# A change to a kernel

A Trainium2 kernel in raw Bass. Each change is traced through the code before it is run; then its result is given, and at the end why.

## The inputs

The reference program's inputs, by name, type and shape:

~~~text
x: float32 [16, 224, 512]
ctx_1024: float32 [16, 750, 512]
ctxb_2048x32: float32 [16, 750, 32]
g_xattn: float32 [1]
g_ffn: float32 [1]
L0_xattn_Wq: float32 [512, 512]
L0_xattn_bq: float32 [512]
L0_xattn_Wk: float32 [512, 512]
L0_xattn_bk: float32 [512]
L0_xattn_Wv: float32 [512, 512]
L0_xattn_bv: float32 [512]
L0_xattn_Wo: float32 [512, 512]
L0_xattn_bo: float32 [512]
L0_ffn_router_w: float32 [512, 16]
L0_ffn_wg_r: float32 [16, 512, 128]
L0_ffn_wu_r: float32 [16, 512, 128]
L0_ffn_wd_r: float32 [16, 128, 512]
L0_ffn_wg_s: float32 [2, 512, 256]
L0_ffn_wu_s: float32 [2, 512, 256]
L0_ffn_wd_s: float32 [2, 256, 512]
~~~

## The kernel

This version passes the check below. Parts that the changes do not touch are left out, as marked.

~~~python
from contextlib import ExitStack
import concourse.bass as bass
from concourse import mybir
F32 = mybir.dt.float32
F32R = mybir.dt.float32r
I32 = mybir.dt.int32
U32 = mybir.dt.uint32
ACT = mybir.ActivationFunctionType
ALU = mybir.AluOpType
AX = mybir.AxisListType
P = 128
B, L, D = 16, 224, 512
S, NF = 750, 32
H, DH = 16, 32
DC = D // P
HC = H // DC
QT, QW = 2, L // 2
KT, KW = 6, S // 6
T = B * L
EPS = 1e-5
THRESHOLD = 0.1
GATE_LOW = 0.1
SCORE_SCALE = float(DH) ** -0.5
HALF_N = (512, S - 512)
# ... lines 25 to 32 stand in the diff
        return i - sum(j < i for j in (*YT, LOGITS))
    return n * ITEMS + i - 3
SPLITS = 10
RESULT_HEADS = (2, 3)
LOGIT_HEAD = 4
ATTEND_HEADS = (5, 9, 13)
VALUE_HEADS = (0, 1, 2, 3, 4)
XT_HEAD = 5
SPLIT_HEADS = (6, 7, 8, 10, 11, 12, 13, 14, 15)
def attention_phase(nc, x, ctx_t, ctxb, g_xattn, wq, bq, wk, bk, wv, bv, wo, bo, router_w,
                    x1, xn_rows, xn_cols, logits):
    q_dram = nc.dram_tensor("q_parts", (B, DC, HC, 2, DH, L), F32, kind="Internal").ap()
    energy_dram = nc.dram_tensor("energy", (B, S), F32, kind="Internal").ap()
    gate_dram = nc.dram_tensor("gate", (B, S), F32, kind="Internal").ap()
    es = ExitStack()
    with es:
# ... lines 49 to 54 left out
        wq_sb = sb("wq_sb", [P, DC, D])
        wo_sb = sb("wo_sb", [P, DC, D])
        wk_hi = sb("wk_hi", [P, DC, D], F32R)
        wk_lo = sb("wk_lo", [P, DC, D], F32R)
        wv_hi = sb("wv_hi", [P, DC, D], F32R)
        wv_lo = sb("wv_lo", [P, DC, D], F32R)
        ctx_raw = sb("ctx_raw", [P, 2, S])
# ... lines 62 to 70 left out
        v_sb = sb("v_sb", [P, KT, D])
        probs = sb("probs", [P, 2, QT, S])
        probs_t = sb("probs_t", [P, HC, KT, L])
        x_in = sb("x_in", [QW, QT, D])
        x_res = sb("x_res", [QW, QT, D])
# ... lines 76 to 82 left out
        bo_t = sb("bo_t", [P, D])
# ... lines 84 to 117 left out
        bo_ready = sem("bo_ready")
        dve_chain = sem("dve_chain")
        raw_in = [sem(f"raw_in{r}") for r in range(2)]
        x_loaded = sem("x_loaded")
        gate_loaded = sem("gate_loaded")
        res_loaded = sem("res_loaded")
# ... lines 124 to 132 left out
        ctx_lo_done = sem("ctx_lo_done")
# ... lines 134 to 137 left out
        proj_read = sem("proj_read")
# ... lines 139 to 148 left out
        pv_done = sem("pv_done")
        normed = sem("normed")
        out_done = sem("out_done")
        res_ready = sem("res_ready")
        res_done = sem("res_done")
        PRE = {"exped": 1, "flipped": 4, "pv_done": 1, "normed": 1, "rec_x_done": 1,
               "proj_read": 1, "lo_done": 1, "res_done": 2, "x1_stored": 16, "logits_stored": 16}
        K_SET, Q_SET = 16 * 4 * HC, 16 * 2
        def by_vector(h, p):
            return p == 1
        ACT_CHUNK, DVE_CHUNK = 2 * HC, HC
        def copied_before(h, p, vector):
            return sum(by_vector(i, j) == vector for i in range(h + 1) for j in range(3) if (i, j) <= (h, p))
        TABS = 16 * 10
        NORM_LINKS = 6
# ... lines 164 to 169 stand in the diff
            sp.dma_start(flat_t[0:B * KT, 0:KW * NF],
                         ctxb.rearrange("b (c t) f -> (b c) (t f)", c=KT)).then_inc(ctxb_in, 16)
            sp.dma_start(v_sb[:, 0:DC, :], wk.rearrange("(c p) n -> p c n", p=P)).then_inc(tabs_in, 16)
# ... lines 173 to 181 stand in the diff
            def load_gate(n):
                sp.dma_start(gate_b[:, :], gate_dram[bass.ds(n, 1), :].broadcast_to([P, S])).then_inc(gate_loaded, 16)
            def store_q(n):
                sp.wait_ge(lo_done, PRE["lo_done"] + n * SPLITS + 2)
                for c in range(DC):
# ... lines 187 to 199 stand in the diff
                ring = c % 2
                split = at_batch(PRE["lo_done"] + 4 + 2 * c, SPLITS, n)
                stored = at_batch(16 * 2 * DC, 16 * 2 * DC, n)
                if heads_done is not None:
                    for t in range(QT):
                        sp.wait_ge(scored[t], heads_done)
                sp.wait_ge(lo_done, split)
                sp.wait_ge(q_stored, stored)
                for j in range(HC):
                    for row in range(4):
                        k_sb = k_hi if row < 2 else k_lo
                        sp.dma_start(k_stack[row * DH:(row + 1) * DH, ring * HC + j, :].bitcast(F32),
                                     k_sb[j * DH:(j + 1) * DH, c, :].bitcast(F32)).then_inc(k_stacked[ring], 16)
                for rep in range(2):
# ... lines 214 to 221 stand in the diff
            sp.dma_start(wo_sb[:, :, :], wo.rearrange("(c p) n -> p c n", p=P)).then_inc(tabs_in, 16)
            sp.dma_start(rw_sb[:, :, :], router_w.rearrange("(c p) e -> p c e", p=P)).then_inc(tabs_in, 16)
            sp.dma_start(bq_col[:, :], bq).then_inc(tabs_in, 16)
            sp.dma_start(bk_col[:, :], bk).then_inc(tabs_in, 16)
            sp.dma_start(bv_col[:, :], bv).then_inc(tabs_in, 16)
            sp.dma_start(bo_t[:, :], bo.rearrange("(a n) -> a n", a=1).broadcast_to([P, D])).then_inc(tabs_in, 16)
            sp.dma_start(g_col[:, :], g_xattn.rearrange("(a n) -> a n", a=1).broadcast_to([P, 1])).then_inc(tabs_in, 16)
            sp.wait_ge(dve_chain, 1)
            sp.dma_start(energy_dram.rearrange("b (c t) -> (b c) t", c=KT),
                         xn_t[0:B * KT, 0, 0:KW]).then_inc(energy_out, 16)
            sp.wait_ge(energy_out, 16)
# ... lines 233 to 239 stand in the diff
            load_gate(0)
            store_q(0)
            stack(0, 0)
            stack(0, 1)
            def batch(b, first, last):
                n = b + 1
                if not last:
                    sp.wait_ge(proj_done, item(b, XT1) + 1)
# ... lines 248 to 266 stand in the diff
                    for c in range(2):
                        stack(n, c, at_batch((c + 3) * HC, H, b))
                sp.wait_ge(res_done, PRE["res_done"] + b * QT + QT)
                sp.dma_start(x1[bass.ds(b * L, L), :].rearrange("(t p) d -> p t d", p=QW), x_res[:, :, :])\
                    .then_inc(x1_stored, 16)
            batch(0, True, False)
            with sp.Fori(1, B - 1) as b:
# ... lines 274 to 280 stand in the diff
            sp.wait_ge(logits_stored, PRE["logits_stored"] + B * 16)
        @block.gpsimd
        def _(pool):
            pool.memset(ident[:, :], 0.0).then_inc(consts, 1)
            pool.memset(minus_half[:, :], -0.5).then_inc(consts, 1)
            pool.memset(zero[:, :], 0.0).then_inc(consts, 1)
            pool.wait_ge(consts, 3)
            pool.affine_select(out=ident[:, :], in_=ident[:, :], compare_op=ALU.not_equal, fill=1.0,
                               base=0, pattern=[[-1, P]], channel_multiplier=1).then_inc(consts, 1)
            pool.wait_ge(consts, 4)
            def remainder(lo, full, hi):
                return nc.gpsimd.tensor_tensor(lo, full, hi.bitcast(F32), ALU.subtract)
            def norm_power(p):
                pool.wait_ge(var_ready, p + 1)
                nc.gpsimd.tensor_tensor(rstd0[:, :], var_eps[:, :], minus_half[0:QW, :], ALU.pow).then_inc(rstd0_ready, 1)
            def ctx_remainder(n, d):
                pool.wait_ge(ctx_hi_done, n * DC + d + 1)
                remainder(ctx_lo[:, d, :], ctx_raw[:, d % 2, :], ctx_hi[:, d, :]).then_inc(ctx_lo_done, 1)
# ... lines 299 to 307 left out
            def spread_reciprocals(b, c):
                pool.wait_ge(rec_done, b * DC + c + 1)
                pool.wait_ge(pv_done, PRE["pv_done"] + b * DC + c)
                nc.gpsimd.tensor_tensor(rec_x[:, :, :].rearrange("p t (h w) -> p (t h) w", w=DH),
                                        rec[:, :, :].rearrange("p t h -> p (t h)").unsqueeze(2).broadcast_to([QW, QT * HC, DH]),
                                        zero[0:QW, :].unsqueeze(2).broadcast_to([QW, QT * HC, DH]), ALU.add)\
                    .then_inc(rec_x_done, 1)
            pool.wait_ge(tabs_in, TABS)
            for i, (lo, tmp, hi) in enumerate(((wk_lo, v_sb[:, 0:DC, :], wk_hi), (wv_lo, wv_tmp, wv_hi))):
                pool.wait_ge(w_hi, i + 1)
                remainder(lo[:, :, :], tmp, hi[:, :, :]).then_inc(w_lo, 1)
            norm_power(0)
            for d in range(DC):
                ctx_remainder(0, d)
            for i in range(SPLITS):
                split_remainder(0, i)
            def batch(b, first, last):
                n = b + 1
                if not first:
# ... lines 327 to 336 stand in the diff
                        ctx_remainder(n, d)
                    split_remainder(n, 0)
                    split_remainder(n, 1)
                spread_reciprocals(b, 1)
                if not last:
# ... lines 342 to 347 stand in the diff
                spread_reciprocals(b, 3)
                if not last:
                    split_remainder(n, SPLITS - 1)
            batch(0, True, False)
            with pool.Fori(1, B - 1) as b:
                batch(b, False, False)
            batch(B - 1, False, True)
            norm_power(2 * B - 1)
        @block.scalar
        def _(act):
            act.wait_ge(tabs_in, TABS)
            act.activation(tanh_g[:, :], g_col[:, :], ACT.Tanh).then_inc(tanh_ready, 1)
            def exponentials(b, h):
                for t in range(QT):
                    act.wait_ge(maxed[t], b * H + h + 1)
                    act.wait_ge(flipped, PRE["flipped"] + b * 3 * H + 3 * (h - 1))
                    act.activation(probs[0:QW, h % 2, t, :], score[t][0:QW, 0:S], ACT.Exp,
                                   bias=neg_max[:, h % 2, t:t + 1], accum_out=row_sum[:, t, h:h + 1]).then_inc(exped[t], 1)
            def copy_flipped(b, h, pieces=range(3)):
                for p in pieces:
                    if not by_vector(h, p):
                        act.wait_ge(flipped, PRE["flipped"] + b * 3 * H + 3 * h + p + 1)
                        act.activation(probs_t[0:KW, h % HC, 2 * p:2 * p + 2, :].rearrange("k a q -> k (a q)"),
                                       flip[(3 * h + p) % 2][0:KW, 0:2 * L], ACT.Relu).then_inc(copied_act, 1)
            def copy_values(n, kt):
                act.wait_ge(proj_done, item(n, VALUES[kt]) + 1)
                act.activation(v_sb[0:KW, kt, :], proj[0:KW, :], ACT.Copy).then_inc(proj_read, 1)
            def split_high(n, i, first):
                act.wait_ge(proj_read, PRE["proj_read"] + item(n, Q0 + i) + 1)
# ... lines 377 to 382 left out
                    c, half = divmod(i - 2, 2)
                    at, w = half * HALF_K[0], HALF_K[half]
                    if not first:
                        act.wait_ge(k_stacked[c % 2], K_SET * (2 * n + c // 2 - 1))
                    act.activation(k_hi[:, c, at:at + w], fresh[:, 0:w], ACT.Copy).then_inc(hi_done, 1)
            for i in range(SPLITS):
                split_high(0, i, True)
            copy_values(0, 0)
            exponentials(0, 0)
            def batch(b, last):
                n = b + 1
                for h in range(H):
                    if h in ATTEND_HEADS:
                        exponentials(b, h)
                        copy_flipped(b, h - 1)
# ... lines 398 to 406 stand in the diff
                if not last:
                    split_high(n, SPLITS - 1, False)
                    exponentials(n, 0)
                    copy_values(n, 0)
            batch(0, False)
            with act.Fori(1, B - 1) as b:
                batch(b, False)
            batch(B - 1, True)
        @block.vector
        def _(dve):
            links = [0]
            def link(ins, base=0):
                links[0] += 1
                ins.then_inc(dve_chain, 1)
                dve.wait_ge(dve_chain, base + links[0])
            free = {"exped": exped, "flipped": [flipped], "pv_done": [pv_done], "normed": [normed],
                    "rec_x_done": [rec_x_done], "proj_read": [proj_read], "lo_done": [lo_done],
                    "res_done": [res_done], "x1_stored": [x1_stored], "logits_stored": [logits_stored]}
            given = [(s, PRE[name]) for name, sems in free.items() for s in sems]
# ... lines 426 to 428 left out
            link(nc.vector.tensor_reduce(xn_t[0:B * KT, 0, 0:KW],
                                         flat_t[0:B * KT, 0:KW * NF].rearrange("p (t f) -> p t f", f=NF),
                                         axis=AX.X, op=ALU.add, apply_absolute_value=True))
# ... lines 432 to 434 left out
            def norm_statistics(rows, p, base):
# ... lines 436 to 440 left out
                nc.vector.tensor_scalar(var_eps[:, :], moments[:, :, 1], EPS, None, ALU.add).then_inc(var_ready, 1)
            def norm_factor(p, base):
# ... lines 443 to 445 left out
                link(nc.vector.tensor_scalar(newton[:, :], newton[:, :], -0.5, 1.5, ALU.mult, ALU.add), base)
                link(nc.vector.tensor_tensor(rstd[:, :], rstd0[:, :], newton[:, :], ALU.mult), base)
            def normalize(rows, done):
                for t in range(QT):
                    nc.vector.tensor_scalar(rows[:, t, :], rows[:, t, :], moments[:, t, 0:1], rstd[:, t:t + 1],
                                            ALU.subtract, ALU.mult).then_inc(done, 1)
# ... lines 452 to 457 left out
            def result_statistics(m, p, base):
                dve.wait_ge(res_done, PRE["res_done"] + m * QT + QT)
                norm_statistics(x_res, p, base)
            def normalize_result(m, p, base):
                norm_factor(p, base)
                dve.wait_ge(x1_stored, PRE["x1_stored"] + m * 16 + 16)
                normalize(x_res, xn2_ready)
            def copy_result(k, t):
                dve.wait_ge(proj_done, k + 1)
                nc.vector.tensor_copy(out_t[:, :, t * QW:(t + 1) * QW],
                                      proj[:, 0:DC * QW].rearrange("p (c q) -> p c q", c=DC)).then_inc(proj_read, 1)
            def copy_logits(k, m):
                dve.wait_ge(proj_done, k + 1)
                dve.wait_ge(logits_stored, PRE["logits_stored"] + m * 16)
                nc.vector.tensor_copy(logit_sb[:, :, :].rearrange("p t e -> p (t e)"), proj[0:QW, 0:QT * E_R])\
                    .then_inc(proj_read, 1)
            def ctx_high(n, d, first):
                ring = d % 2
                dve.wait_ge(raw_in[ring], 16 * (2 * n + d // 2 + 1))
                if not first:
                    dve.wait_ge(proj_done, item(n, 0))
                nc.vector.tensor_copy(ctx_hi[:, d, :], ctx_raw[:, ring, :]).then_inc(ctx_hi_done, 1)
            def copy_xt(n, t):
                dve.wait_ge(proj_done, item(n, XT0 + t) + 1)
                nc.vector.tensor_copy(xn_t[:, :, t * QW:(t + 1) * QW],
                                      proj[:, 0:DC * QW].rearrange("p (c q) -> p c q", c=DC)).then_inc(proj_read, 1)
            def read_split(n, i):
                dve.wait_ge(proj_done, item(n, Q0 + i) + 1)
                dve.wait_ge(lo_done, PRE["lo_done"] + n * SPLITS + i)
                if i < 2:
                    for k in range(2):
                        c = 2 * i + k
                        ins = nc.vector.tensor_scalar(fresh[:, k * L:(k + 1) * L], proj[:, k * L:(k + 1) * L],
                                                      bq_col[:, c:c + 1], None, ALU.add)
                    ins.then_inc(proj_read, 1)
                else:
                    c, half = divmod(i - 2, 2)
                    at, w = half * HALF_K[0], HALF_K[half]
                    if i == 2:
                        dve.wait_ge(gate_loaded, n * 16 + 16)
                    nc.vector.scalar_tensor_tensor(fresh[:, 0:w], proj[:, 0:w], bk_col[:, c:c + 1],
                                                   gate_b[:, at:at + w], ALU.add, ALU.mult).then_inc(proj_read, 1)
# ... lines 500 to 504 left out
            def copy_flipped(b, h):
                for p in range(3):
                    if by_vector(h, p):
                        dve.wait_ge(flipped, PRE["flipped"] + b * 3 * H + 3 * h + p + 1)
                        nc.vector.tensor_scalar(probs_t[0:KW, h % HC, 2 * p:2 * p + 2, :].rearrange("k a q -> k (a q)"),
                                                flip[(3 * h + p) % 2][0:KW, 0:2 * L], 0.0, None, ALU.max)\
                            .then_inc(copied_dve, 1)
            def reciprocals(b, c, base):
                for t in range(QT):
                    dve.wait_ge(exped[t], PRE["exped"] + b * H + (c + 1) * HC)
                dve.wait_ge(rec_x_done, PRE["rec_x_done"] + b * DC + c)
                link(nc.vector.reciprocal(rec[:, :, :], row_sum[:, :, c * HC:(c + 1) * HC]), base)
                nc.vector.tensor_scalar(rec[:, :, :], rec[:, :, :], 0.0, None, ALU.max).then_inc(rec_done, 1)
            def normalize_output(b, c, first, base):
                dve.wait_ge(pv_done, PRE["pv_done"] + b * DC + c + 1)
# ... lines 520 to 526 left out
            link(nc.vector.tensor_scalar(e_max[:, :], e_max[:, :], 1.0 / NF, 1e-8, ALU.mult, ALU.add))
# ... lines 528 to 530 left out
            nc.vector.tensor_scalar(gate_b[0:B, :], gate_b[0:B, :], GATE_LOW, SCORE_SCALE, ALU.add, ALU.mult)\
                .then_inc(gate_ready, 1)
            normalize_input(0, 0)
            for d in range(DC):
                ctx_high(0, d, True)
            dve.wait_ge(bvwo_done, 1)
            dve.wait_ge(tanh_ready, 1)
            link(nc.vector.tensor_tensor(bo_t[:, :], pv[:, :], bo_t[:, :], ALU.add))
            nc.vector.tensor_scalar(bo_t[:, :], bo_t[:, :], tanh_g[:, :], None, ALU.mult).then_inc(bo_ready, 1)
            for t in range(QT):
                copy_xt(0, t)
            for i in range(SPLITS):
                read_split(0, i)
            maxima(0, 0)
            setup_links = links[0]
            def batch(b, first, last):
                n = b + 1
                base = setup_links if first else setup_links + b * BATCH_LINKS - NORM_LINKS
                links[0] = 0
                for h in range(H):
                    if h and h % HC == 0:
# ... lines 552 to 564 stand in the diff
                        copy_flipped(b, h - 1)
                    if h == 0 and not first:
                        result_statistics(b - 1, 2 * b, base)
                    if h == 1 and not first:
                        normalize_result(b - 1, 2 * b, base)
                    if not last:
                        if h == 2:
                            input_statistics(n, 2 * b + 1, base)
                        if h == 3:
# ... lines 574 to 587 stand in the diff
                    read_split(n, SPLITS - 1)
                normalize_output(b, DC - 1, first, base)
                if not last:
                    maxima(n, 0)
                dve.wait_ge(res_ready, b + 1)
                for t in range(QT):
                    dve.wait_ge(out_done, b * QT + t + 1)
                    nc.vector.scalar_tensor_tensor(x_res[:, t, :], flip[t][0:QW, :], tanh_g[0:QW, :], x_res[:, t, :],
                                                   ALU.mult, ALU.add).then_inc(res_done, 1)
                return links[0]
            batch(0, True, False)
            with dve.Fori(1, B - 1) as b:
                assert batch(b, False, False) == BATCH_LINKS
            batch(B - 1, False, True)
            base = setup_links + B * BATCH_LINKS - 2 * NORM_LINKS
# ... lines 603 to 605 left out
            for t in range(QT):
                copy_result(item(B, 0) + t, t)
            copy_logits(item(B, 0) + QT, B - 1)
        @block.tensor
        def _(pe):
            pe.wait_ge(consts, 4)
            pe.wait_ge(tabs_in, TABS)
            for c in range(DC):
                ins = nc.tensor.matmul(pv[:, :], bv_col[:, c:c + 1].broadcast_to([P, P]), wo_sb[:, c, :],
                                       start=(c == 0), stop=(c == DC - 1))
            ins.then_inc(bvwo_done, 1)
            def take_proj(k):
                pe.wait_ge(proj_read, PRE["proj_read"] + k)
            def transpose_x(n, t):
                take_proj(item(n, XT0 + t))
# ... lines 621 to 625 left out
            def transpose_result(k, m, t):
                take_proj(k)
                pe.wait_ge(xn2_ready, m * QT + t + 1)
                for c in range(DC):
                    ins = nc.tensor.transpose(proj[:, c * QW:(c + 1) * QW], x_res[:, t, c * P:(c + 1) * P],
                                              ident[0:QW, 0:QW])
                ins.then_inc(proj_done, 1)
            def route(k):
                take_proj(k)
                for t in range(QT):
                    for c in range(DC):
                        ins = nc.tensor.matmul(proj[0:QW, t * E_R:(t + 1) * E_R], out_t[:, c, t * QW:(t + 1) * QW],
                                               rw_sb[:, c, :], start=(c == 0), stop=(c == DC - 1))
                ins.then_inc(proj_done, 1)
            def project_q(n, i):
                take_proj(item(n, Q0 + i))
# ... lines 642 to 647 left out
            def project_k(n, i):
                c, half = divmod(i, 2)
                at, w = half * HALF_K[0], HALF_K[half]
                take_proj(item(n, K0 + i))
                if i == 0:
                    pe.wait_ge(ctx_lo_done, n * DC + DC)
# ... lines 654 to 663 left out
            def project_v(n, kt):
                take_proj(item(n, VALUES[kt]))
# ... lines 666 to 670 left out
            def scores(b, h):
# ... lines 672 to 676 left out
                for t in range(QT):
                    pe.wait_ge(exped[t], PRE["exped"] + b * H + h)
# ... lines 679 to 684 left out
            def wait_copied(b, h, p):
                vector = by_vector(h, p)
                done, each = (copied_dve, DVE_CHUNK) if vector else (copied_act, ACT_CHUNK)
                pe.wait_ge(done, b * DC * each + copied_before(h, p, vector))
            def flip_probs(b, h, pieces):
                if pieces[0] == 0:
                    for t in range(QT):
                        pe.wait_ge(exped[t], PRE["exped"] + b * H + h + 1)
                for p in pieces:
                    g = 3 * h + p
                    if g < 2:
                        pe.wait_ge(res_done, PRE["res_done"] + (b - 1) * QT + g + 1)
# ... lines 697 to 704 left out
            def attend(b, c):
                pe.wait_ge(normed, PRE["normed"] + b * DC + c)
                pe.wait_ge(rec_x_done, PRE["rec_x_done"] + b * DC + c + 1)
# ... lines 708 to 710 left out
                if c == 0:
                    pe.wait_ge(proj_read, PRE["proj_read"] + item(b, ITEMS))
# ... lines 713 to 721 left out
            def project_out(b, t):
                pe.wait_ge(normed, PRE["normed"] + b * DC + DC)
                for c in range(DC):
                    ins = nc.tensor.matmul(flip[t][0:QW, :], out_t[:, c, t * QW:(t + 1) * QW], wo_sb[:, c, :],
                                           start=(c == 0), stop=(c == DC - 1))
                ins.then_inc(out_done, 1)
            for t in range(QT):
                transpose_x(0, t)
            for i in range(2):
                project_q(0, i)
            pe.wait_ge(w_lo, 2)
            for i in range(2 * DC):
                project_k(0, i)
            project_v(0, 0)
            scores(0, 0)
            def batch(b, first, last):
                n = b + 1
                for h in range(H):
                    if h:
# ... lines 741 to 751 stand in the diff
                    if h in VALUE_HEADS:
                        project_v(b, h + 1)
                    elif not last:
                        if h == XT_HEAD:
                            transpose_x(n, 1)
                        elif h in SPLIT_HEADS:
# ... lines 758 to 763 stand in the diff
                flip_probs(b, H - 1, (1, 2))
                attend(b, DC - 1)
                if not last:
                    scores(n, 0)
                    project_v(n, 0)
                for t in range(QT):
                    project_out(b, t)
            batch(0, True, False)
            with pe.Fori(1, B - 1) as b:
                batch(b, False, False)
            batch(B - 1, False, True)
            for t in range(QT):
                transpose_result(item(B, 0) + t, B - 1, t)
            route(item(B, 0) + QT)
TOP, MID = 2, 128
# ... lines 779 to 787 left out
def experts_phase(nc, x1, xn_rows, xn_cols, logits, g_ffn, w_gu, w_d, ws_gu, ws_d, out):
    y_slots = nc.dram_tensor("y_slots", (SLOT_TILES * P, D), F32, kind="Internal").ap()
    outer = ExitStack()
    with outer:
        def sb(name, shape, dt=F32):
            return outer.enter_context(nc.sbuf_tensor(name, shape, dt))
        shared = {
            "gu_hi": sb("sgu_hi", [P, DC, 2 * MID_S], F32R), "gu_lo": sb("sgu_lo", [P, DC, 2 * MID_S], F32R),
            "d_hi": sb("sd_hi", [P, DC, D], F32R), "d_lo": sb("sd_lo", [P, DC, D], F32R),
# ... lines 797 to 801 left out
        with inner:
# ... lines 803 to 805 left out
            d_sb = sbi("d_sb", [P, E_R, D])
# ... lines 807 to 815 left out
def assign_slots(nc, logits, g_ffn, w_gu, w_d, ws_gu, ws_d, shared, gu_sb, d_sb, ident2, routed_in,
                 tanh_g2, weight, slot_i, slot_token, tile_expert, prev_expert):
    es = ExitStack()
    with es:
# ... lines 820 to 829 left out
        sd_raw = sb("sd_raw", [P, DC, D])
        before = sb("before", [QW, P])
# ... lines 832 to 873 left out
        def _(sp):
            sp.dma_start(logit[:, :, :], logits).then_inc(logits_in, 16)
            sp.dma_start(g_col2[:, :], g_ffn.rearrange("(a n) -> a n", a=1).broadcast_to([P, 1])).then_inc(gate_in, 16)
# ... lines 877 to 918 left out
        def _(dve):
# ... lines 920 to 924 left out
            def by_expert(ap):
                return ap.unsqueeze(2).broadcast_to([QW, NTK, E_R])
            def by_token(ap):
                return ap.unsqueeze(1).broadcast_to([QW, NTK, E_R])
# ... lines 929 to 932 left out
            link(nc.vector.tensor_reduce(top[:, :], probs2[:, :, :], axis=AX.X, op=ALU.add))
# ... lines 934 to 936 left out
            for k in range(TOP):
# ... lines 938 to 942 left out
                if k == 0:
                    link(nc.vector.scalar_tensor_tensor(probs2[:, :, :], picked[:, 0, :, :], -2.0, probs2[:, :, :],
                                                        ALU.mult, ALU.add))
            nc.vector.tensor_tensor(any_pick[:, :, :], picked[:, 0, :, :], picked[:, 1, :, :], ALU.add)\
                .then_inc(picks_ready, 1)
            link(nc.vector.tensor_tensor(denom[:, :], top_p[:, 0, :], top_p[:, 1, :], ALU.add))
            link(nc.vector.tensor_scalar(denom[:, :], denom[:, :], 1e-9, None, ALU.add))
            link(nc.vector.reciprocal(denom[:, :], denom[:, :]))
            link(nc.vector.tensor_tensor(weight[:, :, :], top_p[:, :, :],
                                         denom[:, :].unsqueeze(1).broadcast_to([QW, TOP, NTK]), ALU.mult))
# ... lines 953 to 957 left out
            while shift < NTK:
                link(nc.vector.tensor_tensor(run_t[1 - at][:, PAD_T:, :], run_t[at][:, PAD_T:, :],
                                             run_t[at][:, PAD_T - shift:PAD_T + NTK - shift, :], ALU.add))
# ... lines 961 to 965 left out
            link(nc.vector.tensor_tensor(full, count.unsqueeze(2).broadcast_to([P, E_R, MAX_TILES]),
                                         fill[:, :].unsqueeze(1).broadcast_to([P, E_R, MAX_TILES]), ALU.is_gt))
            link(nc.vector.tensor_reduce(run_e[0][:, PAD_E:], full, axis=AX.X, op=ALU.add))
            at, shift = 0, 1
            while shift < E_R:
                link(nc.vector.tensor_tensor(run_e[1 - at][:, PAD_E:], run_e[at][:, PAD_E:],
                                             run_e[at][:, PAD_E - shift:PAD_E + E_R - shift], ALU.add))
# ... lines 973 to 976 left out
            link(nc.vector.tensor_tensor(slot_e[:, :, :], earlier[0:QW, :].rearrange("p (t e) -> p t e", e=E_R),
                                         tiles_before, ALU.add))
            link(nc.vector.scalar_tensor_tensor(slot_e[:, :, :], by_token(starts), float(P), slot_e[:, :, :],
                                                ALU.mult, ALU.add))
            for k in range(TOP):
                link(nc.vector.tensor_tensor(key[:, :, :], picked[:, k, :, :], slot_e[:, :, :], ALU.mult))
                link(nc.vector.tensor_reduce(slot_f[:, k, :], key[:, :, :], axis=AX.X, op=ALU.add))
# ... lines 984 to 989 left out
            link(nc.vector.tensor_tensor(passed, ends.unsqueeze(1).broadcast_to([P, SLOT_TILES, E_R]),
                                         tile_iota[:, :].unsqueeze(2).broadcast_to([P, SLOT_TILES, E_R]), ALU.is_le))
            link(nc.vector.tensor_reduce(expert_f[:, :], passed, axis=AX.X, op=ALU.add))
# ... lines 993 to 996 left out
            for n in range(CHUNKS):
# ... lines 998 to 1001 left out
                def against(ap, width):
                    return ap.unsqueeze(2).broadcast_to([QW, CHUNK, width])
                nc.vector.tensor_tensor(row_hot[0:QW, ring, :, :], slot_iota[:, :].unsqueeze(1).broadcast_to([QW, CHUNK, P]),
                                        against(part_f[:, 0, k, t:t + CHUNK], P), ALU.is_equal).then_inc(hot_ready, 1)
                link(nc.vector.tensor_tensor(tile_hot[:, ring, :, :],
                                             tile_iota[0:QW, :].unsqueeze(1).broadcast_to([QW, CHUNK, SLOT_TILES]),
# ... lines 1008 to 1025 left out
def routed_experts(nc, xn_rows, y_slots, gu_sb, d_sb, ident2, slot_token, tile_expert, prev_expert, routed_in):
    es = ExitStack()
    with es:
# ... lines 1029 to 1036 left out
        xg = sb("xg", [P, ASTEP, D])
# ... lines 1038 to 1041 left out
        y_sb = sb("y_sb", [P, ASTEP, D])
# ... lines 1043 to 1067 left out
        def _(pool):
            pool.memset(spare[:, :], 0.0).then_inc(spare_set, 1)
            pool.wait_ge(spare_set, 1)
            def take_waits(n):
                nc.gpsimd.tensor_tensor(spare[:, n:n + 1], spare[:, 7:8], spare[:, 7:8], ALU.add).then_inc(spare_set, 1)
            def step(i, first, last):
# ... lines 1074 to 1078 left out
                nc.gpsimd.tensor_copy(gather_at[:, :], slot_token[:, bass.ds(i * ASTEP, ASTEP)]).then_inc(index_ready, 1)
# ... lines 1080 to 1082 left out
                for k in range(ASTEP):
# ... lines 1084 to 1086 left out
                    nc.gpsimd.indirect_dma_start(xg[:, k, :], None, xn_rows,
                                                 bass.IndirectOffsetOnAxis(ap=gather_at[:, k:k + 1], axis=0))\
# ... lines 1089 to 1093 left out
        def _(sp):
            with sp.Fori(0, STEPS) as i:
                for k in range(ASTEP):
                    sp.wait_ge(y_copied, i * ASTEP + k + 1)
                    sp.dma_start(y_slots[bass.ds((i * ASTEP + k) * P, P), :], y_sb[:, k, :]).then_inc(y_stored[k], 16)
# ... lines 1099 to 1101 left out
        def _(act):
# ... lines 1103 to 1107 left out
            def step(i, first, last):
# ... lines 1109 to 1118 left out
                if last:
# ... lines 1120 to 1126 left out
        def _(dve):
# ... lines 1128 to 1138 left out
            def step(i, first, last):
                for k in range(ASTEP):
# ... lines 1141 to 1143 left out
                    if not (last and k == ASTEP - 1):
# ... lines 1145 to 1154 left out
        def _(pe):
# ... lines 1156 to 1167 left out
            def gate_up(q, k, expert, chunks):
                for c in chunks:
                    ins = nc.tensor.matmul(gu_ps[k % 2][:, 0:GATE_UP], xg_t[:, k % 2, c, :],
                                           gu_sb[:, bass.ds(expert, 1), c, :].rearrange("p a m -> p (a m)"),
# ... lines 1172 to 1174 left out
            def down(q, k, expert, early):
# ... lines 1176 to 1178 left out
                nc.tensor.matmul(y_bank[k % 2][:, :], hid_t2[:, k % 2, :],
                                 d_sb[:, bass.ds(expert, 1), :].rearrange("p a n -> p (a n)"),
                                 start=True, stop=True).then_inc(y_done2, 1)
            def expert_of(table, q):
                return pe.value_load(table[0:1, bass.ds(q, 1)], min_val=0, max_val=E_R - 1)
            def step(i, first, last):
                expert = expert_of(tile_expert, i * ASTEP)
                for k in range(ASTEP):
# ... lines 1187 to 1199 left out
                    elif not last:
# ... lines 1201 to 1204 left out
                if last:
# ... lines 1206 to 1210 left out
def shared_and_combine(nc, x1, xn_cols, y_slots, shared, tanh_g2, weight, slot_i, out):
    es = ExitStack()
    with es:
# ... lines 1214 to 1227 left out
        total = sb("total", [QW, GT, D])
        routed = sb("routed", [QW, GT, TOP, D])
# ... lines 1230 to 1258 left out
        def _(sp):
            def load_cols(g):
                for k in range(BATCHES):
                    sp.dma_start(xc[:, :, k * L:(k + 1) * L],
                                 xn_cols[bass.ds(g * BATCHES + k, 1), :, :, :].rearrange("a p c q -> p (a c) q"))\
                        .then_inc(xc_in, 16)
            def load_total(g):
                sp.dma_start(total[:, :, :], x1[bass.ds(g * GTOK, GTOK), :].rearrange("(t p) d -> p t d", p=QW))\
# ... lines 1267 to 1269 left out
            def step(g, last):
                if not last:
                    sp.wait_ge(xc_ready, g + 1)
                    load_cols(g + 1)
                for t in range(GT):
                    sp.wait_ge(combined, PRE4["combined"] + GT * g + t + 1)
                    sp.dma_start(out[bass.ds(g * GTOK + t * QW, QW), :], total[:, t, :]).then_inc(out_stored, 16)
                if not last:
# ... lines 1278 to 1282 left out
        def _(pool):
            pool.memset(spare2[:, :], 0.0).then_inc(spare_set2, 1)
            pool.wait_ge(spare_set2, 1)
            def take_waits(n):
                nc.gpsimd.tensor_tensor(spare2[:, n:n + 1], spare2[:, 7:8], spare2[:, 7:8], ALU.add).then_inc(spare_set2, 1)
            def step(g, first):
# ... lines 1289 to 1293 left out
                nc.gpsimd.tensor_copy(gather_at2[:, :, :], slot_i[:, :, bass.ds(g * GT, GT)]).then_inc(index_ready2, 1)
# ... lines 1295 to 1297 left out
                for t in range(GT):
# ... lines 1299 to 1301 left out
                    for k in range(TOP):
                        nc.gpsimd.indirect_dma_start(routed[:, t, k, :], None, y_slots,
                                                     bass.IndirectOffsetOnAxis(ap=gather_at2[:, k, t:t + 1], axis=0))\
# ... lines 1305 to 1309 left out
        def _(act):
            def step(g, last):
# ... lines 1312 to 1317 left out
        def _(dve):
# ... lines 1319 to 1333 left out
            def step(g, last):
# ... lines 1335 to 1346 left out
                if not last:
                    split_cols(g + 1, base)
                for t in range(GT):
# ... lines 1350 to 1352 left out
                    nc.vector.scalar_tensor_tensor(total[:, t, :], down_bank[t][0:QW, :], tanh_g2[0:QW, :], total[:, t, :],
                                                   ALU.mult, ALU.add).then_inc(bank_read, 1)
                    dve.wait_ge(bank_read, PRE4["bank_read"] + GT * g + t + 1)
                    dve.wait_ge(routed_got[t], 32 * g + 32)
                    for k in range(TOP):
                        ins = nc.vector.scalar_tensor_tensor(total[:, t, :], routed[:, t, k, :],
                                                             weight[:, k, bass.ds(g * GT + t, 1)], total[:, t, :],
                                                             ALU.mult, ALU.add)
# ... lines 1361 to 1369 left out
        def _(pe):
            def step(g, last):
                pe.wait_ge(xc_ready, g + 1)
                for j in range(SC):
                    pe.wait_ge(hid_done3, PRE4["hid_done3"] + SC * g + j - 1)
                    for bank, done, at in ((gate_bank, gate_done2, j * P), (up_bank, up_done2, MID_S + j * P)):
# ... lines 1376 to 1380 left out
                        ins.then_inc(done, 1)
# ... lines 1382 to 1392 left out
def kernel(**inputs):
# ... lines 1394 to 1397 left out
    laid = {
        "x": a["x"],
        "ctx_t": a["ctx_1024"].transpose(0, 2, 1).reshape(B, DC, P, S).transpose(0, 2, 1, 3),
# ... lines 1401 to 1413 left out
        "ws_d": a["L0_ffn_wd_s"].reshape(MID_S, D),
# ... lines 1415 to 1420 left out
    out = nc.dram_tensor("out", (T, D), F32, kind="ExternalOutput").ap()
    program(nc, out=out, **dram)
    result = run(nc, [arrays], core_ids=[0])
    return result.results[0]["out"].reshape(B, L, D)
def program(nc, x, ctx_t, ctxb, g_xattn, wq, bq, wk, bk, wv, bv, wo, bo,
            g_ffn, router_w, w_gu, w_d, ws_gu, ws_d, out):
    x1 = nc.dram_tensor("x1", (T, D), F32, kind="Internal").ap()
    xn_rows = nc.dram_tensor("xn_rows", (T, D), F32, kind="Internal").ap()
    xn_cols = nc.dram_tensor("xn_cols", (B, P, DC, L), F32, kind="Internal").ap()
    logits = nc.dram_tensor("logits", (QW, B * QT, E_R), F32, kind="Internal").ap()
    attention_phase(nc, x, ctx_t, ctxb, g_xattn, wq, bq, wk, bk, wv, bv, wo, bo, router_w, x1, xn_rows, xn_cols, logits)
    experts_phase(nc, x1, xn_rows, xn_cols, logits, g_ffn, w_gu, w_d, ws_gu, ws_d, out)
~~~

## The check

Each version is built for the chip and then run in the instruction-level simulator with its race detector on. The run must end, and the outputs must be finite and agree with the reference within bounds. A version can fail by a data race, a semaphore race, a deadlock, NaN or inf, wrong values, a read of memory that it has not written, or a refusal by the build. The simulator fills memory that was never written with NaN and refuses most reads of bytes that still belong to an earlier tile.

## Change 1, to the kernel above

~~~diff
--- before.py
+++ after.py
@@ -25,8 +25,8 @@
 HALF_K = (376, S - 376)
 E_R = 16
 XT0, XT1, Q0, Q1, K0 = 0, 1, 2, 3, 4
-VALUES = (12, 13, 14, 16, 18, 20)
-YT, LOGITS = (15, 17), 19
+VALUES = (12, 13, 14, 15, 17, 19)
+YT, LOGITS = (16, 18), 20
 ITEMS = 21
 def item(n, i):
     if isinstance(n, int) and n == 0:
@@ -164,6 +164,9 @@
         BATCH_LINKS = 2 * NORM_LINKS + 2 * DC
         flat_t = probs_t[:, :, :, :].rearrange("p a b c -> p (a b c)")
         wv_tmp = probs[:, :, :, :].rearrange("p a b c -> p (a b c)")[:, 0:DC * D].rearrange("p (c n) -> p c n", c=DC)
+        def load_raw(queue, n, d):
+            queue.dma_start(ctx_raw[:, d % 2, :],
+                            ctx_t[bass.ds(n, 1), :, d, :].rearrange("a p s -> p (a s)")).then_inc(raw_in[d % 2], 16)
         block = es.enter_context(nc.Block())
         @block.sync
         def _(sp):
@@ -173,9 +176,6 @@
             def at_batch(first, each, n):
                 value = first + each * n
                 return value if isinstance(n, int) else sp.snap(sp.to_reg(value))
-            def load_raw(n, d):
-                sp.dma_start(ctx_raw[:, d % 2, :],
-                             ctx_t[bass.ds(n, 1), :, d, :].rearrange("a p s -> p (a s)")).then_inc(raw_in[d % 2], 16)
             def load_x(n):
                 sp.dma_start(x_in[:, :, :],
                              x[bass.ds(n, 1), :, :].rearrange("a (t p) d -> p (a t) d", p=QW)).then_inc(x_loaded, 16)
@@ -187,13 +187,14 @@
                     for part, q_sb in enumerate((q_hi, q_lo)):
                         sp.dma_start(q_dram[bass.ds(n, 1), c, :, part, :, :].rearrange("a j p q -> (a j) p q"),
                                      q_sb[:, c, :].bitcast(F32)).then_inc(q_stored, 16)
-            def store_normalized(m, cols_read, logits_read):
+            def store_normalized(m, cols_read):
                 sp.wait_ge(xn2_ready, m * QT + QT)
                 sp.dma_start(xn_rows[bass.ds(m * L, L), :].rearrange("(t p) d -> p t d", p=QW), x_res[:, :, :])\
                     .then_inc(rows_stored, 16)
                 sp.wait_ge(proj_read, cols_read)
                 sp.dma_start(xn_cols[bass.ds(m, 1), :, :, :].rearrange("a p c q -> p (a c) q"), out_t[:, :, :])\
                     .then_inc(cols_stored, 16)
+            def store_logits(m, logits_read):
                 sp.wait_ge(proj_read, logits_read)
                 sp.dma_start(logits[:, bass.ds(m * QT, QT), :], logit_sb[:, :, :]).then_inc(logits_stored, 16)
             def stack(n, c, heads_done=None):
@@ -214,8 +215,8 @@
                     sp.dma_start(q_stack[rep * 64:(rep + 1) * 64, ring * HC:(ring + 1) * HC, :].bitcast(F32),
                                  q_dram[bass.ds(n, 1), c, :, :, :, :].rearrange("a j w p q -> (a w p) j q"))\
                         .then_inc(q_stacked[ring], 16)
-            load_raw(0, 0)
-            load_raw(0, 1)
+            load_raw(sp, 0, 0)
+            load_raw(sp, 0, 1)
             load_x(0)
             sp.dma_start(wv_tmp, wv.rearrange("(c p) n -> p c n", p=P)).then_inc(tabs_in, 16)
             sp.dma_start(wq_sb[:, :, :], wq.rearrange("(c p) n -> p c n", p=P)).then_inc(tabs_in, 16)
@@ -233,7 +234,7 @@
             sp.dma_start(gate_b[0:B, :], energy_dram).then_inc(energy_in, 16)
             for d in (2, 3):
                 sp.wait_ge(ctx_lo_done, d - 1)
-                load_raw(0, d)
+                load_raw(sp, 0, d)
             sp.wait_ge(gate_ready, 1)
             sp.dma_start(gate_dram, gate_b[0:B, :]).then_inc(gate_out, 16)
             sp.wait_ge(gate_out, 16)
@@ -248,19 +249,17 @@
                     load_x(n)
                     for d in (0, 1):
                         sp.wait_ge(ctx_lo_done, b * DC + d + 3)
-                        load_raw(n, d)
+                        load_raw(sp, n, d)
                     sp.wait_ge(proj_read, PRE["proj_read"] + item(b, VALUES[0]))
                     load_gate(n)
                 if not first:
-                    store_normalized(b - 1, PRE["proj_read"] + item(b, YT[1]) + 1, PRE["proj_read"] + item(b, LOGITS) + 1)
+                    store_normalized(b - 1, PRE["proj_read"] + item(b, YT[1]) + 1)
                     sp.wait_ge(rows_stored, b * 16)
                 sp.dma_start(x_res[:, :, :], x[bass.ds(b, 1), :, :].rearrange("a (t p) d -> p (a t) d", p=QW))\
                     .then_inc(res_loaded, 16)
                 stack(b, 2, at_batch(HC, H, b))
-                if not last:
-                    for d in (2, 3):
-                        sp.wait_ge(ctx_lo_done, n * DC + d - 1)
-                        load_raw(n, d)
+                if not first:
+                    store_logits(b - 1, PRE["proj_read"] + item(b, LOGITS) + 1)
                 stack(b, 3, at_batch(2 * HC, H, b))
                 if not last:
                     store_q(n)
@@ -274,7 +273,8 @@
                 batch(b, False, False)
             batch(B - 1, False, True)
             done = PRE["proj_read"] + item(B, 0)
-            store_normalized(B - 1, done + QT, done + QT + 1)
+            store_normalized(B - 1, done + QT)
+            store_logits(B - 1, done + QT + 1)
             sp.wait_ge(x1_stored, PRE["x1_stored"] + B * 16)
             sp.wait_ge(rows_stored, B * 16)
             sp.wait_ge(cols_stored, B * 16)
@@ -327,10 +327,6 @@
                     norm_power(2 * b)
                 if not last:
                     norm_power(2 * b + 1)
-                pool.wait_ge(res_loaded, b * 16 + 16)
-                pool.wait_ge(bo_ready, 1)
-                nc.gpsimd.tensor_tensor(x_res[:, :, :], x_res[:, :, :],
-                                        bo_t[0:QW, :].unsqueeze(1).broadcast_to([QW, QT, D]), ALU.add).then_inc(res_ready, 1)
                 spread_reciprocals(b, 0)
                 if not last:
                     for d in range(DC):
@@ -342,6 +338,10 @@
                     for i in range(2, 5):
                         split_remainder(n, i)
                 spread_reciprocals(b, 2)
+                pool.wait_ge(res_loaded, b * 16 + 16)
+                pool.wait_ge(bo_ready, 1)
+                nc.gpsimd.tensor_tensor(x_res[:, :, :], x_res[:, :, :],
+                                        bo_t[0:QW, :].unsqueeze(1).broadcast_to([QW, QT, D]), ALU.add).then_inc(res_ready, 1)
                 if not last:
                     for i in range(5, SPLITS - 1):
                         split_remainder(n, i)
@@ -398,9 +398,14 @@
                     elif h:
                         copy_flipped(b, h - 1, (0, 1))
                         exponentials(b, h)
-                        copy_flipped(b, h - 1, (2,))
                     if h in VALUE_HEADS:
                         copy_values(b, h + 1)
+                    if h and h not in ATTEND_HEADS:
+                        copy_flipped(b, h - 1, (2,))
+                    if h == XT_HEAD + 1 and not last:
+                        for d in (2, 3):
+                            act.wait_ge(ctx_lo_done, n * DC + d - 1)
+                            load_raw(act, n, d)
                     if not last and h in SPLIT_HEADS:
                         split_high(n, SPLIT_HEADS.index(h), False)
                 copy_flipped(b, H - 1)
@@ -552,13 +557,11 @@
                         reciprocals(b, h // HC - 1, base)
                     if h:
                         maxima(b, h)
+                    if h == XT_HEAD and not last:
+                        ctx_high(n, 0, False)
+                        ctx_high(n, 1, False)
                     if h in ATTEND_HEADS:
                         normalize_output(b, ATTEND_HEADS.index(h), first, base)
-                    if h in RESULT_HEADS and not first:
-                        t = RESULT_HEADS.index(h)
-                        copy_result(item(b, YT[t]), t)
-                    if h == LOGIT_HEAD and not first:
-                        copy_logits(item(b, LOGITS), b - 1)
                     if h == XT_HEAD and not last:
                         copy_xt(n, 0)
                     if h:
@@ -574,14 +577,17 @@
                             normalize_input(2 * b + 1, base)
                         if h == XT_HEAD:
                             copy_xt(n, 1)
-                            ctx_high(n, 0, False)
-                            ctx_high(n, 1, False)
+                        if h in SPLIT_HEADS:
+                            read_split(n, SPLIT_HEADS.index(h))
                         if h == XT_HEAD + 1:
                             ctx_high(n, 2, False)
                         if h == XT_HEAD + 2:
                             ctx_high(n, 3, False)
-                        if h in SPLIT_HEADS:
-                            read_split(n, SPLIT_HEADS.index(h))
+                    if h in RESULT_HEADS and not first:
+                        t = RESULT_HEADS.index(h)
+                        copy_result(item(b, YT[t]), t)
+                    if h == LOGIT_HEAD and not first:
+                        copy_logits(item(b, LOGITS), b - 1)
                 reciprocals(b, DC - 1, base)
                 copy_flipped(b, H - 1)
                 if not last:
@@ -741,11 +747,6 @@
                         scores(b, h)
                         if h in ATTEND_HEADS:
                             attend(b, ATTEND_HEADS.index(h))
-                        if h in RESULT_HEADS and not first:
-                            t = RESULT_HEADS.index(h)
-                            transpose_result(item(b, YT[t]), b - 1, t)
-                        if h == LOGIT_HEAD and not first:
-                            route(item(b, LOGITS))
                         if h == XT_HEAD and not last:
                             transpose_x(n, 0)
                         flip_probs(b, h - 1, (0, 1))
@@ -758,6 +759,11 @@
                             split_item(n, SPLIT_HEADS.index(h))
                     if h:
                         flip_probs(b, h - 1, (2,))
+                    if h in RESULT_HEADS and not first:
+                        t = RESULT_HEADS.index(h)
+                        transpose_result(item(b, YT[t]), b - 1, t)
+                    if h == LOGIT_HEAD and not first:
+                        route(item(b, LOGITS))
                 flip_probs(b, H - 1, (0,))
                 if not last:
                     split_item(n, SPLITS - 1)
~~~

### Trace

1. The diff, hunk by hunk.
   - VALUES, YT and LOGITS are renumbered: `proj` items 12 to 20.
   - `load_raw` becomes a shared helper that takes a queue: `ctx_raw`, `raw_in`.
   - `store_logits` is split out of `store_normalized`: `proj_read`, `logits_stored`.
   - The SP setup and batch calls follow. SP loses the in-batch loads of d=2,3, and the logits store moves behind `stack(b, 2)`.
   - Pool: the add into `x_res` moves behind `spread_reciprocals(b, 2)`: `res_loaded`, `bo_ready`, `res_ready`.
   - ACT: `copy_values` goes before piece 2 of `copy_flipped`, and ACT loads d=2,3 at h=6.
   - DVE: `ctx_high(n, 0/1)` goes to the front of h=5, `read_split` goes in front of `ctx_high(n, 2/3)`, and result and logit copies go to the end of the head.
   - PE: `transpose_result` and `route` go behind `flip_probs(..., (2,))`.

2. Do the item numbers match PE's new order? PE does `project_v(n, 0)` at the end of a batch (12), then h=0: 13, h=1: 14, h=2: 15 then YT 16, h=3: 17 then YT 18, h=4: 19 then logits 20. This equals the new constants. In batch 0, `item(0, 17)` is 17-1=16 and `item(0, 19)` is 19-2=17, so the batch has 18 items, and `item(1, 0)` = 21-3 = 18. The numbering is consistent.

3. Are the consumers of `proj` in the same order? At h=2 ACT runs `exponentials(b, 2)`, then `copy_values(b, 3)`, then piece 2; PE runs `project_v(b, 3)`, then the flip of piece 2, then `transpose_result`. DVE reaches `copy_result` after `maxima` and `copy_flipped`. `take_proj` makes every item wait for all earlier reads. Nothing circular appears here. `attend(b, 0)` waits for `item(b, ITEMS)`, 21b+18 for b≥1, which is the read of item 20; DVE issues that read at the end of h=4, before h=5.

4. Does `store_normalized` still protect `x_res`? It waits for `proj_read` at `item(b, YT[1]) + 1` beyond PRE, so both transposes of `x_res` have been read. `rows_stored` at b*16 closes the row store before the `x_res` load. `logit_sb` is rewritten only behind `dve.wait_ge(logits_stored, PRE["logits_stored"] + m * 16)`. These closures hold.

5. Does the moved Pool add lose an order? It still waits for `res_loaded` and `bo_ready`, and DVE waits for `res_ready` at b+1 before it reads `x_res` at the batch end. The load depends on work up to h=3 only, so the Pool wait behind `spread_reciprocals(b, 2)` (h=12) is met.

6. Can `raw_in` be met by the wrong DMA now that two queues raise it? For ring 0, SP loads (n,0), ACT loads (n,2) after `ctx_lo_done` n*4+1, and SP loads (n+1,0) after n*4+3. Each `ctx_lo_done` follows `ctx_high` of that chunk, which had waited for its own `raw_in` value. So there is one in-flight load per semaphore. The Trainium skill states that a DMA issued from ACT is HWDGE, like one from SP, so the queue is legal.

7. `ctx_high(n, 0)` and `(n, 1)` at the front of h=5: is `ctx_hi` still being read? They wait for `proj_done` at `item(n, 0)`, which counts every projection of batch b through item 20 (item 17 in batch 0). PE issues those before `scores(b, 5)`, which `maxima(b, 5)` needs. SP loads the raw chunks at the batch start. This is closed.

8. The DVE swap at h=6 and h=7. The new order is
   `if h in SPLIT_HEADS: read_split(n, SPLIT_HEADS.index(h))`, then `ctx_high(n, 2, False)` at h=6 and `ctx_high(n, 3, False)` at h=7. SPLIT_HEADS starts (6, 7, 8), so h=6 is i=0 and h=7 is i=1. Does `read_split` wait on something that needs the later `ctx_high`? It contains `dve.wait_ge(lo_done, PRE["lo_done"] + n * SPLITS + i)`.

9. Batch b=0, n=1, h=6: the value is 1+10+0=11. PRE gives 1 and the ten setup `split_remainder(0, i)` give 10, so 11 is reached. `project_q(1, 0)` needs XT1 read, which DVE did at h=5. `read_split(1, 0)` finishes. `ctx_high(1, 2)` needs `raw_in[0]` at 16*(2+1+1)=64: ACT loads it at h=6 after `ctx_lo_done` 5, which Pool reaches with `ctx_remainder(1, 0)`. So h=6 passes.

10. h=7: `read_split(1, 1)` waits for `lo_done` ≥ 1+10+1 = 12. The twelfth count is `split_remainder(1, 0)` on Pool. That helper's body is left out, but the counting agrees with `store_q`, which waits for `n * SPLITS + 2` after the two q splits: one count per split.

11. Where does Pool stand? Its batch order is `spread_reciprocals(b, 0)`, then `for d in range(DC):` with `ctx_remainder(n, d)` for all four d, and only then `split_remainder(n, 0)`. `ctx_remainder(1, 3)` begins with `pool.wait_ge(ctx_hi_done, n * DC + d + 1)` = 4+3+1 = 8. The counts so far are 4 from setup and 3 from d=0,1,2, so 7. The eighth is `ctx_high(1, 3)`, which DVE issues at h=7 after `read_split(1, 1)`.

12. Is there any other source for either count? `ctx_hi_done` is raised only in `ctx_high`, on DVE. `lo_done` is raised by the setup PRE counts and the Pool splits in the printed code. Pool is one in-order instruction stream; the Trainium skill gives each engine its own stream and makes cross-engine order semaphores only. DVE cannot step past its wait to reach `ctx_high(1, 3)`, and Pool cannot step past `ctx_remainder(1, 3)` to reach the split. The cycle is closed: DVE waits for `lo_done` 12, Pool waits for `ctx_hi_done` 8.

13. The old text had `ctx_high(n, 3)` before `read_split(n, 1)` at h=7, so Pool could run remainder 3 and then split 0. The swap removes exactly that order. No data-dependent branch avoids it; batch 0 has `last` False, so it is entered on the first trip.

14. Weighing: the item numbering, the `x_res` and `raw_in` orders and the PE moves all close. The cycle at h=7 of batch 0 is certain on every schedule, and no earlier race shows in the printed lines. The forecast is a hang: DVE and Pool wait on each other, and the other engines stop behind them.

Verdict before the run: it deadlocks (chance of passing: 3 in 100).

### Result

The version deadlocked.

~~~text
DeadlockException: Deadlock detected!
simulate(): machine quiescent with 10 timeline(s) still parked — deadlock:
  Core 0: PL waits for DVE, DVE waits for PL.
  The program has branches, so an instruction said to be still to come may never run.
  Core 0: PL is stuck at I-644 (TensorTensor, kernel.py:292): ctx_hi_done (Sem128) is 7 and must be >= 8. DVE I-1795 (TensorCopy, kernel.py:484) would add 1, but comes 3 instructions after I-1791, where DVE is stuck; 4 more instructions would add to it.
  Core 0: DVE is stuck at I-1791 (TensorScalarPtr, kernel.py:495): lo_done (Sem136) is 11 and must be >= 12. PL I-646 (TensorTensor, kernel.py:292) would add 1, but comes 1 instruction after I-644, where PL is stuck; 19 more instructions would add to it.
  Core 0: SP is stuck at I-181 (DMACopy, kernel.py:188): lo_done (Sem136) is 11 and must be >= 13. PL I-646 (TensorTensor, kernel.py:292) would add 1, but comes 1 instruction after I-644, where PL is stuck; 19 more instructions would add to it.
  Core 0: PE is stuck at I-3041 (EventSemaphore, just before kernel.py:662): proj_read (Sem134) is 22 and must be >= 23. ACT I-1041 (Activation, kernel.py:374) would add 1, but comes 72 instructions after I-924
~~~

## Trying a fix

Steps 10 to 12 found this fault: DVE's `lo_done` 11 against 12 is `read_split(1, 1)`, and PL's `ctx_hi_done` 7 against 8 is `ctx_remainder(1, 3)`. `ctx_high(n, 3, False)` has to precede that split; head 6 may keep the new order.

~~~diff
--- before.py
+++ after.py
@@ -578,10 +578,10 @@
                         if h == XT_HEAD:
                             copy_xt(n, 1)
+                        if h == XT_HEAD + 2:
+                            ctx_high(n, 3, False)
                         if h in SPLIT_HEADS:
                             read_split(n, SPLIT_HEADS.index(h))
                         if h == XT_HEAD + 1:
                             ctx_high(n, 2, False)
-                        if h == XT_HEAD + 2:
-                            ctx_high(n, 3, False)
                     if h in RESULT_HEADS and not first:
                         t = RESULT_HEADS.index(h)
~~~

At h=7 `ctx_high(n, 3, False)` needs only the raw chunk that ACT loads at h=6 after `ctx_remainder(n, 1)`. Pool then finishes remainder 3 and reaches split 0, whose high part ACT wrote at h=6, so `lo_done` reaches 12. No count changes. The main risk is a race that the hang hid, among the moved `x_res` add, the result copies or the ACT-issued loads; the printed waits order those. Chance of passing: 85 in 100.

The patched version passed the check.

The pass confirms that `ctx_high(n, 3, False)` before `read_split(n, 1)` ends the hang; the patched version was not run on a chip. The patch cures the fault and gives up the change's order at h=7 only; h=6 keeps it. Pool's call order is another possible place to mend, so "has to precede" holds only while Pool runs remainder 3 before split 0. The forecast's "needs only the raw chunk" is false: `ctx_high` also has `dve.wait_ge(proj_done, item(n, 0))`, met earlier. That forecast also rested on left-out lines: the body of `split_remainder` and most of `normalize_output` are not printed, so "the printed waits order those" could not be fully checked.

## Why change 1 failed

Each engine has its own instruction stream, and engines synchronize only through semaphores; the Trainium skill's architecture page states this, and the code's waits apply it. A count that stands behind a blocked wait in the same stream cannot arrive. Before the change, DVE issued `ctx_high(n, 3, False)` ahead of `read_split(n, 1)`, so the unchanged Pool loop could finish. By this rule a chip would hang too (not run).

The trace in hindsight. The forecast of a hang was right, and steps 11 and 12 decided it. Step 10 rested on the left-out body of `split_remainder`, taking one count per split from `store_q`; the message bears it out, since I-646 would add 1 to `lo_done`, which stood at 11 = 1+10 after the ten setup splits. PE's wait for 23 also fits: 1 plus 18 items of batch 0 plus XT0, XT1 and Q0 gives 22, with Q1 unread. The first run stopped in batch 0, so it could not test the closures of steps 3 to 7 on later trips; the patched version ran all batches with those parts of the change in place and passed.

To carry over. When a change moves a wait, or a call that raises a count, on one engine, list the order of every engine that waits for or raises those counts. Check, with numbers for the first trip and a later one, that no wait needs a count which, directly or through other engines' waits, stands behind that same wait.
